# A change to a kernel

A Trainium2 kernel in Tile. Each change is traced through the code before it is run; then its result is given, and at the end why.

## The kernel

This version passes the check below. Lines that stand in the diff are not repeated here, as marked.

~~~python
from collections import defaultdict
from contextlib import ExitStack
import concourse.bass as bass
import concourse.tile as tile
from concourse import mybir
from concourse.masks import make_identity
from concourse._compat import with_exitstack
F32 = mybir.dt.float32
I32 = mybir.dt.int32
AF = mybir.ActivationFunctionType
ALU = mybir.AluOpType
AX = mybir.AxisListType
PSUM = bass.MemoryType.PSUM
DRAM = bass.MemoryType.DRAM
@with_exitstack
def kernel_body(
    ctx: ExitStack,
    tc: tile.TileContext,
    x: bass.AP,
    src: bass.AP,
    mask: bass.AP,
    wqT: bass.AP,
    bq: bass.AP,
    wkT: bass.AP,
    bk: bass.AP,
    wvT: bass.AP,
    bv: bass.AP,
    lut: bass.AP,
    gate_idxT: bass.AP,
    up_idxT: bass.AP,
    down_idxT: bass.AP,
    out: bass.AP,
):
    nc = tc.nc
    P = 128
    B, C, T = x.shape
    HEADS, D = 16, 16
    LUT = lut.shape[0]
    INTER = gate_idxT.shape[1]
    NEG = 1.0e6
    EPS = 1e-5
    QK = 0.25
    NCH = T // P
    NCC = C // P
    NK = B * NCC
# ... lines 46 to 63 stand in the diff
    nc.vector.memset(eps, EPS)
    lut_b = cpool.tile([P, LUT], F32, tag="lut", name="lut_b")
    lut_x = cpool.tile([P, LUT // 2], I32, tag="lutx", name="lut_x")
    wg = wpool.tile([P, NH, INTER], F32, tag="wg", name="wg")
    wu = wpool.tile([P, NH, INTER], F32, tag="wu", name="wu")
    x2_d = [dpool.tile([P, T], F32, tag=f"x2_{k}", name=f"x2_{k}") for k in range(NK)]
    def row_stats(pool, mv, xt, name):
        st = pool.tile([P, 6], F32, tag="bn", name=f"bn_{name}")
        nc.vector.bn_stats(st, xt)
        nc.vector.bn_aggr(mv, st)
    def row_rstd(mv, rstd, nmr):
        nc.scalar.activation(rstd, mv[:, :, 1], AF.Sqrt, bias=eps)
        nc.vector.reciprocal(rstd, rstd)
        nc.vector.scalar_tensor_tensor(nmr, mv[:, :, 0], -1.0, rstd, ALU.mult, ALU.mult)
    lut_i = lut_b.bitcast(I32)
    def look_up(pool, dst, it, name):
        rows, n = it.shape
        v = nc.vector
        def new(tag):
            return pool.tile([P, n], I32, tag=tag, name=f"{tag}_{name}")[:rows]
        m, ops = [], []
        def low():
            m.append(new("b0"))
            v.tensor_scalar(m[0], it, 31, 31, ALU.logical_shift_left, ALU.arith_shift_right)
        def bit(i):
            m.append(new(f"b{i}"))
            v.tensor_scalar(m[i], it, 1 << i, None, ALU.bitwise_and)
        ops.append(low)
        for i in range(1, 4):
            ops.append(lambda i=i: bit(i))
        d = dst.bitcast(I32)
        got = {}
        def leaf(k, to):
            a, c = lut_x[:rows, k : k + 1], lut_i[:rows, 2 * k : 2 * k + 1]
            v.tensor_scalar(to, m[0], a, c, ALU.bitwise_and, ALU.bitwise_xor)
            got[k] = to
        def join(level, k, k2):
            v.copy_predicated(got[k], m[level], got[k2])
        ops.append(lambda: leaf(0, d))
        ops.append(lambda: leaf(1, new("ta")))
        ops.append(lambda: join(1, 0, 1))
        ops.append(lambda: leaf(2, new("tb")))
        ops.append(lambda: leaf(3, new("ta")))
        ops.append(lambda: join(1, 2, 3))
        ops.append(lambda: join(2, 0, 2))
        ops.append(lambda: leaf(4, new("tb")))
        ops.append(lambda: leaf(5, new("ta")))
        ops.append(lambda: join(1, 4, 5))
        ops.append(lambda: leaf(6, new("tc")))
        ops.append(lambda: leaf(7, new("ta")))
        ops.append(lambda: join(1, 6, 7))
        ops.append(lambda: join(2, 4, 6))
        ops.append(lambda: join(3, 0, 4))
        return ops
    xTs = {}
    def load_x2(pool, n, t):
        xt = pool.tile([P, T], F32, tag="x2", name=f"x2_{n}_{t}", bufs=4)
        nc.sync.dma_start(xt, x2_d[4 * n + t])
        return xt
    def prep_stats(pool, n):
        mv = pool.tile([P, 4, 2], F32, tag="mv", name=f"mv_{n}")
        rstd = pool.tile([P, 4], F32, tag="rs", name=f"rs_{n}")
        nmr = pool.tile([P, 4], F32, tag="nr", name=f"nr_{n}")
        xts = [load_x2(pool, n, t) for t in range(4)]
        for t in range(4):
            row_stats(pool, mv[:, t, :], xts[t], f"f{n}_{t}")
        row_rstd(mv, rstd, nmr)
        xTs[n] = xpool.tile([P, NH, 4 * P], F32, tag="xT", name=f"xT_{n}")
        xns = {}
        def norm(t):
            xns[t] = pool.tile([P, T], F32, tag="xn2", name=f"xn2_{n}_{t}", bufs=2)
            nc.vector.tensor_scalar(
# ... lines 136 to 142 stand in the diff
                    pt[:, h * P : (h + 1) * P], xn[:, h * P : (h + 1) * P], ident
                )
            nc.scalar.copy(
                xTs[n][:, :, t * P : (t + 1) * P], pt.rearrange("p (h r) -> p h r", r=P)
            )
        return norm, turn
    with ExitStack() as att:
        ac = att.enter_context(tc.tile_pool(name="att_const", bufs=1))
        p1 = att.enter_context(tc.tile_pool(name="att1", bufs=1))
        p2 = att.enter_context(tc.tile_pool(name="att2", bufs=2))
        pp = att.enter_context(tc.tile_pool(name="att_p", bufs=3))
        lp = att.enter_context(tc.tile_pool(name="lookup", bufs=1))
# ... lines 155 to 168 stand in the diff
        nmr1 = ac.tile([P, NK], F32, tag="nmr1", name="nmr1")
# ... lines 170 to 195 stand in the diff
        def norm1(b, eng):
            xn = inp[b][1]
            for o in range(NCC):
                i = b * NCC + o
                eng.tensor_scalar(
# ... lines 201 to 589 stand in the diff
    ("ctx_2048", False),
    ("mask_Bx1x2048_fk1", False),
    ("L0_xattn_Wq", True),
    ("L0_xattn_bq", False),
    ("L0_xattn_Wk", True),
    ("L0_xattn_bk", False),
    ("L0_xattn_Wv", True),
    ("L0_xattn_bv", False),
    ("L0_ffn_lut", False),
    ("L0_ffn_gate_idx", True),
    ("L0_ffn_up_idx", True),
    ("L0_ffn_down_idx", True),
]
_OUTS = [((16, 256, 512), "float32")]
def kernel(**inputs):
    import numpy as _np
    import concourse.bacc as _bacc
    import concourse.tile as _tile
    from concourse import mybir as _mybir
    from concourse.bass_utils import run_bass_kernel_spmd as _run
    nc = _bacc.Bacc("TRN2", target_bir_lowering=False, num_devices=1)
    arrays, args = {}, []
    for name, turned in _INS:
        a = _np.asarray(inputs[name])
        a = _np.ascontiguousarray(a.T if turned else a)
        arrays[f"in_{name}_dram"] = a
        args.append(
            nc.dram_tensor(
                f"in_{name}_dram", a.shape, _mybir.dt.from_np(a.dtype), kind="ExternalInput"
            ).ap()
        )
    for i, (shape, dtype) in enumerate(_OUTS):
        dt = _mybir.dt.from_np(_np.dtype(dtype))
        args.append(nc.dram_tensor(f"out_{i}_dram", shape, dt, kind="ExternalOutput").ap())
    with _tile.TileContext(nc) as tc:
        kernel_body(tc, *args)
    r = _run(nc, [arrays], core_ids=[0])
    return r.results[0]["out_0_dram"]
~~~

## The check

Each version is built for the chip and then run in the instruction-level simulator with its race detector on. The run must end, and the outputs must be finite and agree with the reference within bounds. A version can fail by a data race, a semaphore race, a deadlock, NaN or inf, wrong values, a read of memory that it has not written, or a refusal by the build. The simulator fills memory that was never written with NaN and refuses most reads of bytes that still belong to an earlier tile. Tile gives a tile its slot at its first write; tiles of one tag take their slots in the order in which the code first writes them, while other ready work may be reordered; a deadlock over slots is found when the kernel is built.

## Change 1, to the kernel above

~~~diff
--- before.py
+++ after.py
@@ -46,18 +46,17 @@
     NU = 2 * NK
     NH = T // P
     NO = (INTER + P - 1) // P
-    AHEAD = 14
-    NSTEP = 8 * NU
+    AHEAD = 7
+    NSTEP = NCH * NU
     PIECE = INTER // 4
     ctx.enter_context(tc.manual_schedule())
     cpool = ctx.enter_context(tc.tile_pool(name="const", bufs=1))
     wpool = ctx.enter_context(tc.tile_pool(name="ffnw", bufs=1))
     rpool = ctx.enter_context(tc.tile_pool(name="res", bufs=2))
-    xpool = ctx.enter_context(tc.tile_pool(name="xT", bufs=2))
+    xpool = ctx.enter_context(tc.tile_pool(name="xT", bufs=3))
     dpool = ctx.enter_context(tc.tile_pool(name="dram", bufs=1, space=DRAM))
-    ps_sc = ctx.enter_context(tc.tile_pool(name="ps_sc", bufs=6, space=PSUM))
-    ps_pv = ctx.enter_context(tc.tile_pool(name="ps_pv", bufs=1, space=PSUM))
-    ps_m = ctx.enter_context(tc.tile_pool(name="ps_m", bufs=1, space=PSUM))
+    ps_a = ctx.enter_context(tc.tile_pool(name="ps_a", bufs=2, space=PSUM))
+    ps_b = ctx.enter_context(tc.tile_pool(name="ps_b", bufs=4, space=PSUM))
     ident = cpool.tile([P, P], F32, tag="ident", name="ident")
     make_identity(nc, ident)
     eps = cpool.tile([P, 1], F32, tag="eps", name="eps")
@@ -136,7 +135,7 @@
                 xns[t], xts[t], rstd[:, t : t + 1], nmr[:, t : t + 1], ALU.mult, ALU.add
             )
         def turn(t):
-            pt = ps_m.tile([P, 512], F32, tag="m", name=f"pt_{n}_{t}")
+            pt = ps_b.tile([P, 512], F32, tag="b", name=f"pt_{n}_{t}")
             xn = xns.pop(t)
             for h in range(NH):
                 nc.tensor.transpose(
@@ -155,14 +154,14 @@
         wq = ac.tile([P, NCC, C], F32, tag="wq", name="wq")
         wk = ac.tile([P, NCC, C], F32, tag="wk", name="wk")
         wv = ac.tile([P, NCC, C], F32, tag="wv", name="wv")
-        bqc = ac.tile([P, NCC], F32, tag="bqc", name="bqc")
-        bkc = ac.tile([P, NCC], F32, tag="bkc", name="bkc")
         bvb = ac.tile([P, C], F32, tag="bvb", name="bvb")
-        mrow = ac.tile([B * NCH, P], F32, tag="mrow", name="mrow")
-        mcol = ac.tile([P, B * NCH], F32, tag="mcol", name="mcol")
+        rows = ac.tile([B * NCH + 2 * NCC, P], F32, tag="rows", name="rows")
+        cols = ac.tile([P, B * NCH + 2 * NCC], F32, tag="cols", name="cols")
+        bqc = cols[:, B * NCH : B * NCH + NCC]
+        bkc = cols[:, B * NCH + NCC : B * NCH + 2 * NCC]
         mrows = ac.tile([P, T], F32, tag="mrows", name="mrows")
         mq16, mk16 = mrows[0:B], mrows[32 : 32 + B]
-        zeros, ones = mrows[64:65], mrows[96:97]
+        zeros, ones = mrows[64:80], mrows[96:104]
         mcomp = ac.tile([P, B, 32], F32, tag="mcomp", name="mcomp")
         mv1 = ac.tile([P, NK, 2], F32, tag="mv1", name="mv1")
         rstd1 = ac.tile([P, NK], F32, tag="rstd1", name="rstd1")
@@ -170,26 +169,24 @@
         qps = [ac.tile([P, T], F32, tag=f"qp{i}", name=f"qp{i}") for i in range(4)]
         kps = [ac.tile([P, T], F32, tag=f"kp{i}", name=f"kp{i}") for i in range(4)]
         vas = [ac.tile([P, NCH, HEADS, 32], F32, tag=f"va{i}", name=f"va{i}") for i in range(2)]
-        def four(row):
-            return row.rearrange("p (o t) -> p o t", o=1).to_broadcast([1, 4, T])
-        def x_of(b):
-            return x[b].rearrange("(o p) t -> p o t", p=P)
-        def load_xs(b):
-            xs = p2.tile([P, NCC, T], F32, tag="xs", name=f"xs_{b}", bufs=2)
-            nc.sync.dma_start(xs, x_of(b))
-            return xs
-        def stats1(b, xs):
+        qds = [dpool.tile([8, 32, T], F32, tag=f"qd{i}", name=f"qd{i}") for i in range(2)]
+        kds = [dpool.tile([8, 32, T], F32, tag=f"kd{i}", name=f"kd{i}") for i in range(2)]
+        def eight(row):
+            return row.rearrange("p (o t) -> p o t", o=1).to_broadcast([1, 8, T])
+        def stats1(b):
             for o in range(NCC):
-                row_stats(p2, mv1[:, b * NCC + o, :], xs[:, o, :], f"a{b}_{o}")
+                xs = rpool.tile([P, T], F32, tag="x2", name=f"xs_{b}_{o}", bufs=4)
+                nc.sync.dma_start(xs, x[b, o * P : (o + 1) * P, :])
+                row_stats(p2, mv1[:, b * NCC + o, :], xs, f"a{b}_{o}")
         def rstd1_of(lo, hi):
             at = slice(lo * NCC, hi * NCC)
             row_rstd(mv1[:, at, :], rstd1[:, at], nmr1[:, at])
         inp = {}
         def load_b(b):
+            xn = p2.tile([P, NCC, T], F32, tag="xn", name=f"xn_{b}")
+            nc.sync.dma_start(xn, x[b].rearrange("(o p) t -> p o t", p=P))
             cx = p2.tile([P, NCC, T], F32, tag="ctx", name=f"ctx_{b}")
             nc.sync.dma_start(cx, src[b].rearrange("(o p) t -> p o t", p=P))
-            xn = p2.tile([P, NCC, T], F32, tag="xn", name=f"xn_{b}")
-            nc.sync.dma_start(xn, x_of(b))
             mb = p2.tile([P, T], F32, tag="mb", name=f"mb_{b}")
             nc.sync.dma_start(mb, mask[b, 0].partition_broadcast(P))
             inp[b] = (cx, xn, mb)
@@ -201,389 +198,376 @@
                     xn[:, o, :], xn[:, o, :], rstd1[:, i : i + 1], nmr1[:, i : i + 1],
                     ALU.mult, ALU.add,
                 )
+        nc.gpsimd.memset(zeros, 0.0)
+        nc.gpsimd.memset(ones, 1.0)
+        nc.gpsimd.dma_start(
+            rows[0 : B * NCH], mask.rearrange("b o (c p) -> (b o c) p", p=P)
+        )
+        for i, w in enumerate((bq, bk)):
+            at = B * NCH + NCC * i
+            nc.gpsimd.dma_start(rows[at : at + NCC], w.rearrange("(o p) -> o p", p=P))
+        nc.gpsimd.dma_start(mq16, mask[:, 0, :])
+        nc.gpsimd.dma_start(mk16, mask[:, 0, :])
         load_b(0)
-        nc.scalar.dma_start(wk, wkT.rearrange("(o p) n -> p o n", p=P))
-        nc.scalar.dma_start(wq, wqT.rearrange("(o p) n -> p o n", p=P))
-        nc.scalar.dma_start(bqc, bq.rearrange("(o p) -> p o", p=P))
-        nc.scalar.dma_start(bkc, bk.rearrange("(o p) -> p o", p=P))
-        nc.scalar.dma_start(mq16, mask[:, 0, :])
-        nc.scalar.dma_start(mk16, mask[:, 0, :])
-        nc.scalar.dma_start(mrow, mask.rearrange("b o (c p) -> (b o c) p", p=P))
-        nc.scalar.dma_start(wv, wvT.rearrange("(o p) n -> p o n", p=P))
-        nc.scalar.dma_start(bvb, bv.partition_broadcast(P))
-        nc.scalar.dma_start(lut_b, lut.partition_broadcast(P))
+        nc.sync.dma_start(wk, wkT.rearrange("(o p) n -> p o n", p=P))
+        nc.sync.dma_start(wq, wqT.rearrange("(o p) n -> p o n", p=P))
+        for i in range(2):
+            for d in (qds[i], kds[i]):
+                nc.sync.dma_start(
+                    d[:, 16:32, :].rearrange("h r t -> r h t"),
+                    zeros.rearrange("r (o t) -> r o t", o=1).to_broadcast([16, 8, T]),
+                )
+            nc.sync.dma_start(kds[i][:, 17, :], ones)
+        nc.sync.dma_start(wv, wvT.rearrange("(o p) n -> p o n", p=P))
+        nc.sync.dma_start(bvb, bv.partition_broadcast(P))
+        nc.sync.dma_start(lut_b, lut.partition_broadcast(P))
+        for t in vas:
+            nc.gpsimd.memset(t, 1.0)
         for h in range(8):
             nc.gpsimd.dma_start(
                 mcomp[16 * h : 16 * (h + 1)], mask[:, 0, :].rearrange("b (a f) -> a b f", f=32)
             )
-        nc.gpsimd.memset(zeros, 0.0)
-        nc.gpsimd.memset(ones, 1.0)
-        for t in kps + qps:
-            nc.gpsimd.memset(t, 0.0)
-        for t in kps:
-            nc.gpsimd.dma_start(t[17 : P : 32, :], four(ones))
-        for t in vas:
-            nc.gpsimd.memset(t, 1.0)
-        stats1(0, inp[0][1])
+        for o in range(NCC):
+            row_stats(p2, mv1[:, o, :], inp[0][1][:, o, :], f"a0_{o}")
         rstd1_of(0, 1)
         norm1(0, nc.vector)
-        nc.vector.tensor_scalar(bqc, bqc, QK, None, ALU.mult)
         nc.vector.tensor_scalar(mq16, mq16, NEG, None, ALU.mult)
         nc.vector.tensor_scalar(mk16, mk16, -1.0, None, ALU.add)
-        even, odd = lut_i.rearrange("p (k two) -> p two k", two=2)[:, 0], lut_i.rearrange(
-            "p (k two) -> p two k", two=2
-        )[:, 1]
-        nc.vector.tensor_tensor(lut_x, even, odd, ALU.bitwise_xor)
-        pm = ps_m.tile([P, 512], F32, tag="m", name="pmcol")
-        nc.tensor.transpose(pm[:, : B * NCH], mrow, ident[: B * NCH, : B * NCH])
-        nc.scalar.copy(mcol, pm[:, : B * NCH])
-        nat, mbank = {}, {}
-        def project(k, which, o):
+        pc = ps_b.tile([P, 512], F32, tag="b", name="pcols")
+        n = B * NCH + 2 * NCC
+        nc.tensor.transpose(pc[:, :n], rows, ident[:n, :n])
+        nc.vector.tensor_copy(cols, pc[:, :n])
+        nc.vector.tensor_scalar(bqc, bqc, QK, None, ALU.mult)
+        def lut_diff():
+            pairs = lut_i.rearrange("p (k two) -> p two k", two=2)
+            nc.vector.tensor_tensor(lut_x, pairs[:, 0], pairs[:, 1], ALU.bitwise_xor)
+        nat = {}
+        def project(k, which):
             b, oc = divmod(k, NCC)
             cx, xn, mb = inp[b]
             w, src_t = (wk, cx) if which == "k" else (wq, xn)
-            if o == 0:
-                mbank[0] = ps_m.tile([P, 512], F32, tag="m", name=f"p{which}_{k}")
-            nc.tensor.matmul(
-                mbank[0], w[:, o, oc * P : (oc + 1) * P], src_t[:, o, :],
-                start=(o == 0), stop=(o == NCC - 1),
-            )
-            if o == NCC - 1:
-                t = p1.tile([P, T], F32, tag=f"nat{which}", name=f"nat{which}_{k}")
-                if which == "k":
-                    nc.scalar.activation(t, mbank[0], AF.Identity, bias=bkc[:, oc : oc + 1])
-                else:
-                    nc.scalar.activation(
-                        t, mbank[0], AF.Identity, bias=bqc[:, oc : oc + 1], scale=QK
-                    )
-                nc.gpsimd.tensor_tensor(t, t, mb, ALU.mult)
-                nat[which, k] = t
-        def spread(k, e):
+            ps = ps_b.tile([P, 512], F32, tag="b", name=f"p{which}_{k}")
+            for o in range(NCC):
+                nc.tensor.matmul(
+                    ps, w[:, o, oc * P : (oc + 1) * P], src_t[:, o, :],
+                    start=(o == 0), stop=(o == NCC - 1),
+                )
+            t = p1.tile([P, T], F32, tag=f"nat{which}", name=f"nat{which}_{k}")
+            if which == "k":
+                nc.scalar.activation(t, ps, AF.Identity, bias=bkc[:, oc : oc + 1])
+            else:
+                nc.scalar.activation(t, ps, AF.Identity, bias=bqc[:, oc : oc + 1], scale=QK)
+            nc.gpsimd.tensor_tensor(t, t, mb, ALU.mult)
+            nat[which, k] = t
+        def send(k, which):
+            b = k // NCC
+            d, m16 = (kds, mk16) if which == "k" else (qds, mq16)
+            nc.sync.dma_start(d[k % 2][:, 16, :], eight(m16[b : b + 1]))
+            nc.sync.dma_start(d[k % 2][:, 0:16, :], nat.pop((which, k)))
+        def fetch(k, e):
             i = 2 * (k % 2) + e
-            b = k // NCC
-            for which, tiles, m16 in (("k", kps, mk16), ("q", qps, mq16)):
-                f = nat[which, k]
-                for j in range(4):
-                    at = 32 * j + 16 * e
-                    nc.sync.dma_start(tiles[i][32 * j : 32 * j + 16, :], f[at : at + 16, :])
-                nc.sync.dma_start(tiles[i][16 : P : 32, :], four(m16[b : b + 1]))
-                if e == 1:
-                    nat.pop((which, k))
-            nc.sync.dma_start(qps[i][17 : P : 32, :], four(zeros))
+            for d, tiles in ((kds, kps), (qds, qps)):
+                nc.sync.dma_start(tiles[i], d[k % 2].rearrange("(j e) r t -> e j r t", e=2)[e])
         def project_v(k, i):
             b, half = divmod(k, 2)
             cx = inp[b][0]
             c = 2 * half + i
-            if i == 0:
-                mbank[0] = ps_m.tile([P, 512], F32, tag="m", name=f"pv_{b}_{half}")
-            ps = mbank[0]
+            ps = ps_b.tile([P, 512], F32, tag="b", name=f"pv_{b}_{c}")
             for o in range(NCC):
                 nc.tensor.matmul(
-                    ps[:, i * C : (i + 1) * C], cx[:, o, c * P : (c + 1) * P], wv[:, o, :],
+                    ps[:, :C], cx[:, o, c * P : (c + 1) * P], wv[:, o, :],
                     start=(o == 0), stop=(o == NCC - 1),
                 )
-            if i == 1:
-                vt = p1.tile([P, 2, C], F32, tag="vt", name=f"vt_{b}_{half}")
-                nc.scalar.copy(vt, ps.rearrange("p (c n) -> p c n", n=C))
-                va = vas[b % 2]
-                for cc in range(2):
-                    nc.gpsimd.tensor_tensor(vt[:, cc], vt[:, cc], bvb, ALU.add)
-                for cc in range(2):
-                    c = 2 * half + cc
-                    m = mcol[:, b * NCH + c : b * NCH + c + 1]
-                    v4 = vt[:, cc].rearrange("p (h e d) -> p e h d", e=2, d=D)
-                    a4 = va[:, c].rearrange("p (h e) d -> p e h d", e=2)
-                    for e in range(2):
-                        nc.gpsimd.tensor_scalar(
-                            a4[:, e, :, 16 * e : 16 * e + 16], v4[:, e], m, None, ALU.mult
+            vt = p2.tile([P, C], F32, tag="vt", name=f"vt_{b}_{c}")
+            nc.scalar.copy(vt, ps[:, :C])
+            nc.gpsimd.tensor_tensor(vt, vt, bvb, ALU.add)
+            v4 = vt.rearrange("p (h e d) -> p e h d", e=2, d=D)
+            a4 = vas[b % 2][:, c].rearrange("p (h e) d -> p e h d", e=2)
+            m = cols[:, b * NCH + c : b * NCH + c + 1]
+            for e in range(2):
+                nc.gpsimd.tensor_scalar(
+                    a4[:, e, :, 16 * e : 16 * e + 16], v4[:, e], m, None, ALU.mult
+                )
+        nms, pts, us = {}, {}, {}
+        def scores(sa, sb):
+            ua, ca = divmod(sa, NCH) if sa is not None else (None, None)
+            ub, cb = divmod(sb, NCH) if sb is not None else (None, None)
+            if ca == 0:
+                nms[ua] = p2.tile([P, 4, NCH], F32, tag="nm", name=f"nm_{ua}")
+            if sb is not None:
+                pts[sb] = pp.tile([P, 4, T], F32, tag="pt", name=f"pt_{ub}_{cb}")
+            pairs = []
+            for half in range(2):
+                pa = None
+                pbs = {}
+                if sa is not None:
+                    pa = ps_a.tile([P, 2, 512], F32, tag="a", name=f"pa_{ua}_{ca}_{half}")
+                for jj in range(2):
+                    if sa is not None:
+                        j = 2 * half + jj
+                        at = slice(32 * j, 32 * j + 32)
+                        nc.tensor.matmul(
+                            pa[:, jj, :], qps[ua % 4][at, ca * P : (ca + 1) * P],
+                            kps[ua % 4][at, :], start=True, stop=True,
                         )
-        nms, pts, accs, us = {}, {}, {}, {}
-        def quad(a, p):
-            prods = []
-            half = p % 2 if a is None else a % 2
-            if a is not None:
-                u, r = divmod(a, 8)
-                c = r // 2
-                if r == 0:
-                    nms[u] = p2.tile([P, NCH, 4], F32, tag="nm", name=f"nm_{u}")
-                qp, kp = qps[u % 4], kps[u % 4]
-                for jj in range(2):
-                    j = 2 * half + jj
-                    prods.append((jj, "a", u, c, j, qp, kp))
-            if p is not None:
-                u, r = divmod(p, 8)
-                c = r // 2
-                qp, kp = qps[u % 4], kps[u % 4]
-                ph = 1 - (p % 2)
-                if r % 2 == 0:
-                    pts[u, c] = pp.tile([P, 4, T], F32, tag="pt", name=f"pt_{u}_{c}")
-                for jj in range(2):
-                    prods.append((jj, "b", u, c, 2 * ph + jj, qp, kp))
-            prods.sort(key=lambda w: (w[0], w[1]))
-            made = []
-            for jj, kind, u, c, j, qp, kp in prods:
-                ps = ps_sc.tile([P, 512], F32, tag="sc", name=f"p{kind}_{u}_{c}_{j}")
-                w, m = (qp, kp) if kind == "a" else (kp, qp)
-                r = 32 * j
-                nc.tensor.matmul(
-                    ps, w[r : r + 32, c * P : (c + 1) * P], m[r : r + 32, :],
-                    start=True, stop=True,
-                )
-                made.append((kind, u, c, j, ps))
-            for kind, u, c, j, ps in made:
-                if kind == "a":
+                    if sb is not None:
+                        j = 2 * (1 - half) + jj
+                        at = slice(32 * j, 32 * j + 32)
+                        pb = ps_b.tile([P, 512], F32, tag="b", name=f"pb_{ub}_{cb}_{j}")
+                        nc.tensor.matmul(
+                            pb, kps[ub % 4][at, cb * P : (cb + 1) * P],
+                            qps[ub % 4][at, :], start=True, stop=True,
+                        )
+                        pbs[j] = pb
+                pairs.append((half, pa, pbs))
+            for half, pa, pbs in pairs:
+                if pa is not None:
                     nc.vector.tensor_reduce(
-                        nms[u][:, c, j : j + 1], ps, AX.X, ALU.max, negate=True
+                        nms[ua][:, 2 * half : 2 * half + 2, ca], pa, AX.X, ALU.max, negate=True
                     )
-                else:
-                    nc.scalar.activation(pts[u, c][:, j, :], ps, AF.Exp)
+                for j, pb in pbs.items():
+                    nc.scalar.activation(pts[sb][:, j, :], pb, AF.Exp)
         def turn_max(u):
-            ps = ps_m.tile([P, 512], F32, tag="m", name=f"pmx_{u}")
-            nm = nms.pop(u).rearrange("p c j -> p (c j)")
+            ps = ps_b.tile([P, 512], F32, tag="b", name=f"pmx_{u}")
+            nm = nms.pop(u).rearrange("p j c -> p (j c)")
             nc.tensor.transpose(ps[: 4 * NCH, :P], nm, ident)
             mx = p2.tile([4 * NCH, P], F32, tag="mx", name=f"mx_{u}")
             nc.scalar.copy(mx, ps[: 4 * NCH, :P])
-            for c in range(NCH):
-                nc.sync.dma_start(
-                    qps[u % 4][17 : P : 32, c * P : (c + 1) * P], mx[4 * c : 4 * c + 4, :]
-                )
-        def apply_v(u, c):
+            nc.sync.dma_start(
+                qps[u % 4][17 : P : 32, :].rearrange("j (c t) -> j c t", t=P), mx
+            )
+        def apply_v(u, half):
             k, e = divmod(u, 2)
             b, oc = divmod(k, NCC)
-            va = vas[b % 2]
-            if c == 0:
-                accs[u] = ps_pv.tile([P, 512], F32, tag="pv", name=f"pv_{u}")
-            pt = pts.pop((u, c))
-            for j in range(4):
-                nc.tensor.matmul(
-                    accs[u][32 * j : 32 * j + 32, :], va[:, c, 8 * oc + 2 * j + e, :], pt[:, j, :],
-                    start=(c == 0), stop=(c == NCH - 1),
-                )
-            if c == NCH - 1:
-                us[u] = rpool.tile([P, T], F32, tag=f"us{e}", name=f"us_{u}")
-                nc.scalar.copy(us[u], accs.pop(u))
+            ps = ps_b.tile([P, 512], F32, tag="b", name=f"pv_{u}_{half}")
+            for i in range(2):
+                c = 2 * half + i
+                pt = pts.pop(NCH * u + c)
+                for j in range(4):
+                    nc.tensor.matmul(
+                        ps[32 * j : 32 * j + 32, :], vas[b % 2][:, c, 8 * oc + 2 * j + e, :],
+                        pt[:, j, :], start=(i == 0), stop=(i == 1),
+                    )
+            us[u, half] = rpool.tile([P, T], F32, tag=f"us{half}", name=f"us_{u}_{half}", bufs=3 - 2 * half)
+            nc.scalar.copy(us[u, half], ps)
         dens, rbs = {}, {}
+        def add_halves(u):
+            a, b = us[u, 0], us.pop((u, 1))
+            nc.gpsimd.tensor_tensor(a, a, b, ALU.add)
         def take_sums(k, e):
             if e == 0:
-                dens[k] = rpool.tile([P, 32], F32, tag="den", name=f"den_{k}")
-            for j in range(4):
-                d = dens[k][32 * j + 16 * e : 32 * j + 16 * e + 16, :]
-                at = 32 * j + 16 * (1 - e)
-                s = us[2 * k + e][at : at + 1, :]
-                nc.sync.dma_start(d, s.rearrange("p (a f) -> p a f", f=32))
+                dens[k] = p2.tile([P, 32], F32, tag="den", name=f"den_{k}")
+            s = us[2 * k + e, 0][16 * (1 - e) : P : 32, :]
+            nc.sync.dma_start(
+                dens[k][64 * e : 64 * e + 64, :], s.rearrange("j (a f) -> j a f", f=32)
+            )
         def merge(k):
-            b = us.pop(2 * k + 1)
+            a, b = us[2 * k, 0], us.pop((2 * k + 1, 0))
             for j in range(4):
                 at = slice(32 * j + 16, 32 * j + 32)
-                nc.sync.dma_start(us[2 * k][at, :], b[at, :])
+                nc.sync.dma_start(a[at, :], b[at, :])
         def invert(k):
             d = dens[k]
             nc.vector.reciprocal(d, d)
             nc.vector.tensor_tensor(d, d, mcomp[:, k // NCC, :], ALU.mult)
         def send_sums(k):
-            dd = dpool.tile([8, T], F32, tag=f"dd{k % 2}", name=f"dd_{k}")
-            nc.sync.dma_start(dd.rearrange("h (a f) -> (h a) f", f=32), dens.pop(k))
-            rbs[k] = dd
+            d = dens.pop(k)
+            rd = dpool.tile([8, T], F32, tag=f"rd{k % 2}", name=f"rd_{k}")
+            for e in range(2):
+                nc.sync.dma_start(
+                    rd.rearrange("(j e) t -> e j t", e=2)[e], d[64 * e : 64 * e + 64, :]
+                )
+            rbs[k] = rd
         def spread_sums(k):
-            rb = rpool.tile([P, T], F32, tag="rb", name=f"rb_{k}")
+            rb = rpool.tile([P, T], F32, tag="rb", name=f"rb_{k}", bufs=1)
             nc.sync.dma_start(
-                rb,
-                rbs[k].rearrange("h (o t) -> h o t", o=1).to_broadcast([8, 16, T]),
+                rb, rbs[k].rearrange("h (o t) -> h o t", o=1).to_broadcast([8, 16, T])
             )
             b, oc = divmod(k, NCC)
-            xr = rpool.tile([P, T], F32, tag="xr", name=f"xr_{k}")
+            xr = rpool.tile([P, T], F32, tag="xr", name=f"xr_{k}", bufs=1)
             nc.sync.dma_start(xr, x[b, oc * P : (oc + 1) * P, :])
             rbs[k] = (rb, xr)
         def finish_rows(k):
             rb, xr = rbs.pop(k)
-            u = us.pop(2 * k)
+            u = us.pop((2 * k, 0))
             nc.gpsimd.tensor_tensor(u, u, rb, ALU.mult)
             nc.gpsimd.tensor_tensor(u, u, xr, ALU.add)
             nc.sync.dma_start(x2_d[k], u)
-        lumps, after = {}, defaultdict(list)
+        lumps, after = defaultdict(list), defaultdict(list)
+        for u in range(NU):
+            lumps[4 * u + 2].append(lambda u=u: apply_v(u, 0))
+            lumps[4 * u + 4].append(lambda u=u: apply_v(u, 1))
+            after[4 * u + 5].append(lambda u=u: add_halves(u))
         for k in range(NK):
-            t = 16 * k
-            for i, s in enumerate((t - 31, t - 29)):
-                lumps[s] = lambda k=k, i=i: project(k, "k", i)
-            for i, s in enumerate((t - 25, t - 23)):
-                lumps[s] = lambda k=k, i=i: project(k, "q", i)
-            for i, s in enumerate((t - 19, t - 17)):
-                lumps[s] = lambda k=k, i=i: project_v(k, i)
-            lumps[t - 5] = lambda k=k: turn_max(2 * k)
-            lumps[t + 5] = lambda k=k: turn_max(2 * k + 1)
-            after[t - 21].append(lambda k=k: spread(k, 0))
-            after[t - 16].append(lambda k=k: spread(k, 1))
-            after[t + 10].append(lambda k=k: take_sums(k, 0))
-            after[t + 18].append(lambda k=k: (take_sums(k, 1), merge(k)))
-            after[t + 21].append(lambda k=k: invert(k))
-            after[t + 22].append(lambda k=k: send_sums(k))
-            after[t + 24].append(lambda k=k: spread_sums(k))
-            after[t + 27].append(lambda k=k: finish_rows(k))
+            t = 8 * k
+            lumps[t - 17].append(lambda k=k: project(k, "k"))
+            lumps[t - 13].append(lambda k=k: project(k, "q"))
+            lumps[t - 15].append(lambda k=k: project_v(k, 0))
+            lumps[t - 11].append(lambda k=k: project_v(k, 1))
+            lumps[t - 3].append(lambda k=k: turn_max(2 * k))
+            lumps[t + 1].append(lambda k=k: turn_max(2 * k + 1))
+            after[t - 15].append(lambda k=k: send(k, "k"))
+            after[t - 12].append(lambda k=k: send(k, "q"))
+            after[t - 10].append(lambda k=k: fetch(k, 0))
+            after[t - 8].append(lambda k=k: fetch(k, 1))
+            after[t + 6].append(lambda k=k: take_sums(k, 0))
+            after[t + 10].append(lambda k=k: (take_sums(k, 1), merge(k)))
+            after[t + 12].append(lambda k=k: invert(k))
+            after[t + 13].append(lambda k=k: send_sums(k))
+            after[t + 14].append(lambda k=k: spread_sums(k))
+            after[t + 16].append(lambda k=k: finish_rows(k))
         for b in range(1, B):
-            after[max(-33, 32 * b - 52)].append(lambda b=b: load_b(b))
-            after[32 * b - 40].append(lambda b=b: norm1(b, nc.gpsimd))
-        xss = {}
-        for n, b in enumerate(range(1, B)):
-            s = -31 + 2 * n if b < 4 else 8 * (b - 4)
-            after[s - 4].append(lambda b=b: xss.update({b: load_xs(b)}))
-            after[s].append(lambda b=b: stats1(b, xss.pop(b)))
+            after[16 * b - 26].append(lambda b=b: load_b(b))
+            after[16 * b - 19].append(lambda b=b: norm1(b, nc.gpsimd))
+            after[-14 + b if b < 4 else 4 * (b - 4)].append(lambda b=b: stats1(b))
         for lo, hi in ((1, 4), (4, 10), (10, B)):
-            s = -26 if lo == 1 else 8 * (hi - 4) - 6
+            s = -10 if lo == 1 else 4 * (hi - 4) - 3
             after[s].append(lambda lo=lo, hi=hi: rstd1_of(lo, hi))
+        after[-10].append(lut_diff)
         pieces = [
             (w, idx, h, k)
             for k in range(4)
             for w, idx in ((wg, gate_idxT), (wu, up_idxT))
             for h in range(NH)
         ]
-        def load_piece(i):
+        EARLY = 24
+        its = {}
+        def load_piece(pool, i):
             w, idx, h, k = pieces[i]
-            it = lp.tile([P, PIECE], I32, tag="idx", name=f"idx_{i}", bufs=2)
+            it = pool.tile([P, PIECE], I32, tag="idx", name=f"idx_{i}", bufs=2)
             nc.sync.dma_start(it, idx[h * P : (h + 1) * P, k * PIECE : (k + 1) * PIECE])
-            return it
-        its = {}
-        def piece_ops(i):
-            w, idx, h, k = pieces[i]
-            return look_up(lp, w[:, h, k * PIECE : (k + 1) * PIECE], its[i], f"{i}")
-        def next_piece(i):
-            if i + 1 < len(pieces):
-                its[i + 1] = load_piece(i + 1)
-        queue = []
-        state = {"piece": 0, "ops": []}
-        def fill_step(credit):
-            spent = state.get("over", 0.0)
-            while spent < credit:
-                if not state["ops"]:
-                    i = state["piece"]
-                    if i >= len(pieces):
-                        break
-                    if i not in its:
-                        its[i] = load_piece(i)
-                    state["ops"] = piece_ops(i)
-                    next_piece(i)
-                    state["piece"] = i + 1
-                state["ops"].pop(0)()
-                spent += LOOKUP_US
-            state["over"] = spent - credit
-        LOOKUP_US = 0.33
-        its[0] = load_piece(0)
-        first = min(after)
-        last_event = max(after)
-        total_steps = NSTEP + 2
+            its[i] = it
+        def lookups(pool, lo, hi):
+            load_piece(pool, lo)
+            for i in range(lo, hi):
+                w, idx, h, k = pieces[i]
+                ops = look_up(pool, w[:, h, k * PIECE : (k + 1) * PIECE], its.pop(i), f"{i}")
+                if i + 1 < hi:
+                    load_piece(pool, i + 1)
+                for op in ops:
+                    op()
+                    yield
+        early = lookups(lp, 0, EARLY)
         blocks = {}
-        for s in range(first, total_steps):
-            a = s + AHEAD
-            a = a if 0 <= a < NSTEP else None
-            p = s if 0 <= s < NSTEP else None
-            if a is not None or p is not None:
-                quad(a, p)
-            if s >= 2 and s % 2 == 0:
-                u, r = divmod(s - 2, 8)
-                if u < NU:
-                    apply_v(u, r // 2)
-            if s in lumps:
-                lumps.pop(s)()
+        for s in range(min(min(after), min(lumps)), NSTEP + 2):
+            sa = s + AHEAD if 0 <= s + AHEAD < NSTEP else None
+            sb = s if 0 <= s < NSTEP else None
+            if sa is not None or sb is not None:
+                scores(sa, sb)
+            for fn in lumps.pop(s, ()):
+                fn()
             for fn in after.pop(s, ()):
                 fn()
-            if s >= -14:
-                fill_step(0.39)
-            if s in (NSTEP - 34, NSTEP - 18):
-                n = (s - NSTEP + 34) // 16
+            if s >= -AHEAD:
+                for _ in range(2 if s % 8 else 1):
+                    next(early, None)
+            if s in (NSTEP - 17, NSTEP - 9):
+                n = (s - NSTEP + 17) // 8
                 blocks[n] = prep_stats(rpool, n)
-            if NSTEP - 32 <= s < NSTEP:
-                n, t2 = divmod(s - NSTEP + 32, 16)
-                if t2 in (0, 6, 8, 12):
-                    blocks[n][0]((0, 6, 8, 12).index(t2))
-                if t2 in (1, 7, 9, 13):
-                    blocks[n][1]((1, 7, 9, 13).index(t2))
+            if s >= NSTEP - 16:
+                n, t2 = divmod(s - NSTEP + 16, 8)
+                if n < 2:
+                    if t2 % 2 == 0:
+                        blocks[n][0](t2 // 2)
+                    else:
+                        blocks[n][1](t2 // 2)
+        for s in sorted(lumps):
+            for fn in lumps[s]:
+                fn()
         for s in sorted(after):
             for fn in after[s]:
                 fn()
-        fill_step(1e9)
+        for _ in early:
+            pass
     with ExitStack() as ffn:
         wd_pool = ffn.enter_context(tc.tile_pool(name="wd", bufs=1))
         lp = ffn.enter_context(tc.tile_pool(name="lookup2", bufs=1))
         f1 = ffn.enter_context(tc.tile_pool(name="ffn1", bufs=1))
-        f2 = ffn.enter_context(tc.tile_pool(name="ffn2", bufs=2))
         wd = wd_pool.tile([P, NO, T], F32, tag="wd", name="wd")
         nblocks = NK // 4
+        FIRST = 3
         def rows_of(o):
             return min(P, INTER - o * P)
-        dops, dits = [], {}
-        def load_d(o):
-            it = lp.tile([P, T], I32, tag="idxd", name=f"idx_d{o}", bufs=2)
-            rows = rows_of(o)
-            nc.sync.dma_start(it[:rows], down_idxT[o * P : o * P + rows, :])
-            dits[o] = it[:rows]
-        load_d(0)
-        left = {"o": 0}
-        def fill_d(n):
-            for _ in range(n):
-                if not dops:
-                    o = left["o"]
-                    if o >= NO:
-                        return
-                    dops.extend(look_up(lp, wd[: rows_of(o), o, :], dits[o], f"d{o}"))
-                    if o + 1 < NO:
-                        load_d(o + 1)
-                    left["o"] = o + 1
-                dops.pop(0)()
-        hts = {}
-        def gate_up(n, between=None):
-            xT = xTs.pop(n)
-            hts[n] = []
+        def lookups_d():
             for o in range(NO):
                 rows = rows_of(o)
-                at = slice(o * P, o * P + rows)
-                pg = ps_sc.tile([P, 512], F32, tag="sc", name=f"pg_{n}_{o}")
-                pu = ps_sc.tile([P, 512], F32, tag="sc", name=f"pu_{n}_{o}")
-                for ps, w in ((pg, wg), (pu, wu)):
-                    for h in range(NH):
-                        nc.tensor.matmul(
-                            ps[:rows], w[:, h, at], xT[:, h, :],
-                            start=(h == 0), stop=(h == NH - 1),
-                        )
-                sg = f2.tile([P, 4 * P], F32, tag="sg", name=f"sg_{n}_{o}")
-                nc.scalar.activation(sg[:rows], pg[:rows], AF.Silu)
-                ht = f1.tile([P, 4 * P], F32, tag="ht", name=f"ht_{n}_{o}", bufs=2 * NO + 2)
-                nc.vector.tensor_tensor(ht[:rows], sg[:rows], pu[:rows], ALU.mult)
-                hts[n].append((ht, rows))
-                if between is not None:
-                    between(o)
-        def down(n, between=None):
+                it = lp.tile([P, T], I32, tag="idx", name=f"idx_d{o}", bufs=2)
+                nc.sync.dma_start(it[:rows], down_idxT[o * P : o * P + rows, :])
+                for op in look_up(lp, wd[:rows, o, :], it[:rows], f"d{o}"):
+                    op()
+                    yield
+        hts = {n: [] for n in range(nblocks)}
+        def gate_up(n, o):
+            rows = rows_of(o)
+            at = slice(o * P, o * P + rows)
+            ps = ps_a.tile([P, 2, 512], F32, tag="a", name=f"pgu_{n}_{o}")
+            for i, w in enumerate((wg, wu)):
+                for h in range(NH):
+                    nc.tensor.matmul(
+                        ps[:rows, i, :], w[:, h, at], xTs[n][:, h, :],
+                        start=(h == 0), stop=(h == NH - 1),
+                    )
+            sg = rpool.tile([P, 4 * P], F32, tag="us0", name=f"sg_{n}_{o}", bufs=3)
+            nc.scalar.activation(sg[:rows], ps[:rows, 0, :], AF.Silu)
+            ht = f1.tile([P, 4 * P], F32, tag="ht", name=f"ht_{n}_{o}", bufs=FIRST * NO + 2)
+            nc.vector.tensor_tensor(ht[:rows], sg[:rows], ps[:rows, 1, :], ALU.mult)
+            hts[n].append((ht, rows))
+        def down(n):
             hs = hts.pop(n)
-            xrs = [load_x2(f2, n, t) for t in range(4)]
+            xrs = []
             for t in range(4):
-                po = ps_sc.tile([P, 512], F32, tag="sc", name=f"po_{n}_{t}")
+                xrs.append(f1.tile([P, T], F32, tag="xd", name=f"xd_{n}_{t}", bufs=2))
+                nc.sync.dma_start(xrs[t], x2_d[4 * n + t])
+                po = ps_b.tile([P, 512], F32, tag="b", name=f"po_{n}_{t}")
                 for o, (ht, rows) in enumerate(hs):
                     nc.tensor.matmul(
                         po, ht[:rows, t * P : (t + 1) * P], wd[:rows, o, :],
                         start=(o == 0), stop=(o == NO - 1),
                     )
-                ob = f2.tile([P, T], F32, tag="ob", name=f"ob_{n}_{t}", bufs=3)
+                ob = rpool.tile([P, T], F32, tag=("rb", "xr")[t % 2], name=f"ob_{n}_{t}", bufs=1)
                 nc.vector.tensor_tensor(ob, po, xrs[t], ALU.add)
                 b, o = divmod(4 * n + t, NCC)
                 nc.sync.dma_start(out[b, o * P : (o + 1) * P, :], ob)
         def preparing(n):
-            if n >= nblocks:
-                return None
             fn = {}
-            def between(o):
-                if o == 1:
+            def at(i):
+                if n >= nblocks:
+                    return
+                if i == 0:
                     fn["norm"], fn["turn"] = prep_stats(rpool, n)
-                if o in (2, 4, 6, 8):
-                    fn["norm"](o // 2 - 1)
-                if o in (3, 5, 7, 9):
-                    fn["turn"](o // 2 - 1)
-            return between
-        gate_up(0, lambda o: fill_d(10))
-        prep2 = preparing(2)
-        gate_up(1, lambda o: (fill_d(10), prep2(o)))
-        fill_d(1000)
-        down(0)
-        down(1)
-        for n in range(2, nblocks):
-            gate_up(n, preparing(n + 1))
+                elif 1 <= i <= 8:
+                    fn["turn" if i % 2 == 0 else "norm"]((i - 1) // 2)
+            return at
+        late = lookups(lp, EARLY, len(pieces))
+        late_d = lookups_d()
+        def fill(n):
+            for _ in range(n):
+                if next(late, 1) == 1:
+                    next(late_d, None)
+        prep = preparing(2)
+        for i in range(9):
+            prep(i)
+        for o in range(NO):
+            for n in range(FIRST):
+                gate_up(n, o)
+                fill(11)
+        for _ in late:
+            pass
+        for _ in late_d:
+            pass
+        for n in range(FIRST):
+            xTs.pop(n)
+        prep = preparing(FIRST)
+        for n in range(FIRST):
+            down(n)
+            for i in range(3 * n, 3 * n + 3):
+                prep(i)
+        for n in range(FIRST, nblocks):
+            prep = preparing(n + 1)
+            for o in range(NO):
+                gate_up(n, o)
+                prep(o)
+            xTs.pop(n)
             down(n)
 _INS = [
     ("x", False),
~~~

### Trace

1. Hunks in order.
- Constants and pools: `AHEAD = 7`, `NSTEP = NCH * NU`, xT bufs 3, PSUM becomes `ps_a` (2 bufs) and `ps_b` (4 bufs).
- `turn`: bank tag "b".
- Constants: `rows`/`cols` replace mrow, mcol, bqc, bkc; `zeros`, `ones` grow to 16 and 8 rows; DRAM tiles `qds`, `kds`; `stats1` loads into rpool tag "x2".
- Attention: setup DMAs, `project`, `send`, `fetch`, `project_v`, `scores`, `turn_max`, `apply_v` in halves, sums, step tables, lookup generators.
- FFN: `FIRST = 3`, interleaved gate_up, tags us0/rb/xr reused, `ht` bufs FIRST*NO+2, new `xd`.

2. Sizes: the output and transposes give B=16, C=256, T=512, so NCC=2, NCH=4, NK=32, NU=64, NSTEP=256. PSUM: `ps_a` tile [P,2,512] F32 is 4 KiB, two banks, times 2 is four; `ps_b` has four. Total is eight of eight.

3. Does SBUF hold? INTER is not printed. The old `between` ran its last turn at o=9, so NO is at least 10. Take NO=11, INTER=1364 as a trial. The FFN phase in bytes: const about 640; wg and wu 2*21824=43648; xT 24576; rpool about 24832 (x2 8192, xn2 4096, us0 6144, us1 2048, rb 2048, xr 2048, small tiles 256); wd 22528; lookup2 9*2048=18432; ht 35*2048=71680; xd 4096. The sum is 210432. The Trainium skill's SBUF page leaves about 208 KiB = 212992. INTER=1408 adds 1408 bytes and gives 211840, which still fits. NO=12 would not fit; the value is unseen. Attention: 640+43648+24576+24832, ac 45344, p1 4096, p2 about 24000, pp 24576, lookup 12384, about 204100. It fits. The margin in the FFN phase stays a risk.

4. Setup operands. `rows` has 64+4=68 rows: mask fills 0–63, bq 64–65, bk 66–67, so all are written before the transpose with `ident[:n, :n]`. `bqc` is columns 64–65 and `bkc` 66–67, matching order (bq, bk). bqc is scaled after the copy. The memsets start at partitions 64 and 96 and do not overlap mq16 (0–15) or mk16 (32–47).

5. Are the DRAM staging tiles fully written before `fetch`? Rows 16–31 get zeros as r,h,t on both sides ([16,8,512]); kds row 17 gets ones; `send` fills row 16 and rows 0–15. The nat row order is 16h+r, equal to h,r. `fetch` takes heads 2j+e into partitions 32j+r, just as the removed `spread` did at 32*j+16*e. q row 17 arrives as zero, which pass a needs, and `turn_max` overwrites it. These overlapping writes are ordered by Tile dependencies. Closed.

6. Timing for chunk k, t=8k: k projection t-17, sent t-15; q t-13, sent t-12; fetch t-10 and t-8. Next write of the same qds parity is at t+1. natk has one slot: next use t-9, sent before. For u=2k, pass a runs 4u-7..4u-4, `turn_max` at t-3, pass b from 4u. For u=2k+1, pass a ends at t, `turn_max` t+1, pass b t+4. Reuse of qps[u%4]: u-4 ends pass b at 8k-13 for e=0 and 8k-9 for e=1; fetches come at 8k-10 and 8k-8. All are later than the last read.

7. Does `turn_max` place values properly? nm is `p j c`, so mx row is 4j+c; the destination `j (c t) -> j c t` walks partitions 17+32j in dim 0, then c, then t. Dim 0 alone steps partitions. The counts are 4*4*128 against 16*128. The removed code already moved tiles between differently factored shapes, such as [8,16,T] into [128,T].

8. `scores`: pa holds two row tiles j, each in its own bank; every pb is its own bank. `tensor_reduce` of [P,2,512] along X gives [P,2] for `nms[ua][:, 2*half:2*half+2, ca]`. A step takes four ps_b tiles, and the four Exp reads of the preceding step free them; lump tiles are each read immediately. PE and ACT meet them in one order, so no cycle shows.

9. `apply_v`: at s=4u+2, after scores, pt 4u, 4u+1, 4u+2 are alive, three of three; half 0 frees two. At 4u+4, pt 4u+2, 4u+3, 4u+4 are alive, again three. The last is u=63, s=256, inside range up to 257. Each quadrant has its own start at i=0; the Trainium skill's PSUM page has groups in different quadrants of a bank independent.

10. Does us0 with three slots deadlock? us[2k,0] lives t+2 to t+16, us[2k+1,0] t+6 to t+10, us[2k+2,0] from t+10, us[2k+3,0] from t+14. At t+10 the previous us[2k-2,0] ended at t+8, so three are alive; at t+14 us[2k+1,0] has gone, so three. This fits only if a freed slot is taken whichever one it is; strict rotation would make us[2k+3,0] wait for us[2k,0]. Tile allocates slots from a free pool at first write, so us[2k+1,0]'s slot serves. us1: written 4u+4, consumed 4u+5, one slot.

11. Sums: even halves are added at t+5 and read at t+6; odd at t+9 and read at t+10. The row 16*(1-e) is the ones column, since va data sits at 16e. dens partition is 64e+16j+a; mcomp repeats every 16 partitions, so the multiply matches. `send_sums` writes head 2j+e. rb is written t+14, read t+16, next written t+22. Leftover events from 258 on are drained in order.

12. Inputs: load_b at 16b-26, norm1 16b-19, first k projection 16b-17, q 16b-13. ctx of b-2 was last read at 16b-35. vas[b%2] is first rewritten at 16b-15 and b-2's last apply is 16b-16. Stats for b=1..3 at -13..-11, rstd -10; b=4..9 at 0..20, rstd 21; b=10..15 at 24..44, rstd 45. All precede norm1.

13. Lookups: `lut_diff` at -10 precedes the first early op at -7. EARLY=24 covers column pieces k=0..2. gate_up at o=7 may touch the last quarter, but `fill(11)` after each of 21 earlier calls gives 231 ops against 8*15=120, so those columns are written first in code order. wd is completed by `for _ in late_d` before `down`.

14. FFN slots: xT_0..2 occupy three slots; xT_3 is prepared only after all gate_up reads of the first three. ht needs 33 of 35 there. Later `preparing` needs i=0..8, within NO of at least 10. x2_d chunks for block 0 (s=239) and block 1 (247) were stored far earlier. The x2 slots for block 1 free at s=246. Each product has one PSUM input.

15. Weighing: no access is found without its writer or its free slot. The riskiest new access is the us0 reuse at t+14, closed by `merge` at `after[t + 10]` releasing us[2k+1,0], with the FFN space total second. The forecast is a pass.

Verdict before the run: it passes the check (chance of passing: 77 in 100).

### Result

The version passed the check. It also gave the right result on a Trainium2 chip.

## Why change 1 passed

A near version deadlocked:

~~~text
DeadlockException: Deadlock detected!
Tile us_3_0_1005 (needed by I-1006, InstTensorCopy from kernel.py::352) is waiting for a slot of tag 'us0' of pool 'res' (bufs=2); all of that tag's slots are held by us_0_0_524, us_2_0_840.
Tile pb_3_3_1_1032 (needed by I-1033, InstMatmult from kernel.py::317) is waiting for a slot of tag 'b' of pool 'ps_b' (bufs=4); all of that tag's slots are held by pb_3_3_0_1029, pb_3_3_2_1022, pb_3_3_3_1025, pv_3_0_996.
If the tiles on a line above must be live at the same time, raise bufs= for their tag or give some of them another tag.
  line 608, in kernel: with _tile.TileContext(nc) as tc:
~~~

From that version to this one:

~~~diff
--- before.py
+++ after.py
@@ -349,5 +349,5 @@
                         pt[:, j, :], start=(i == 0), stop=(i == 1),
                     )
-            us[u, half] = rpool.tile([P, T], F32, tag=f"us{half}", name=f"us_{u}_{half}")
+            us[u, half] = rpool.tile([P, T], F32, tag=f"us{half}", name=f"us_{u}_{half}", bufs=3 - 2 * half)
             nc.scalar.copy(us[u, half], ps)
         dens, rbs = {}, {}
@@ -508,5 +508,5 @@
                         start=(h == 0), stop=(h == NH - 1),
                     )
-            sg = rpool.tile([P, 4 * P], F32, tag="us0", name=f"sg_{n}_{o}")
+            sg = rpool.tile([P, 4 * P], F32, tag="us0", name=f"sg_{n}_{o}", bufs=3)
             nc.scalar.activation(sg[:rows], ps[:rows, 0, :], AF.Silu)
             ht = f1.tile([P, 4 * P], F32, tag="ht", name=f"ht_{n}_{o}", bufs=FIRST * NO + 2)
@@ -525,5 +525,5 @@
                         start=(o == 0), stop=(o == NO - 1),
                     )
-                ob = rpool.tile([P, T], F32, tag="us1", name=f"ob_{n}_{t}")
+                ob = rpool.tile([P, T], F32, tag=("rb", "xr")[t % 2], name=f"ob_{n}_{t}", bufs=1)
                 nc.vector.tensor_tensor(ob, po, xrs[t], ALU.add)
                 b, o = divmod(4 * n + t, NCC)
~~~

Nearest break: tag `us0`. The code orders three live tiles. In step s=10 `apply_v(2, 0)` writes us_2_0 while us_0_0 (held until `finish_rows(0)` at s=16) and us_1_0 (released by `merge(0)` at s=10) live. In s=14 us_3_0 joins us_0_0 and us_2_0. `bufs=3 - 2 * half` gives three slots to half 0.

The near version left `us0` at the pool's 2, and its message names this trio: us_3_0_1005 waits while us_0_0_524 and us_2_0_840 hold both slots. Its copy thus cannot empty pv_3_0_996, which with three `pb` tiles fills `ps_b`, so pb_3_3_1_1032 (s=15) has no bank. Likely, as the message does not name it, `finish_rows(0)` sits on GpSimd behind the multiply of `project(4, "k")` from s=15, which needs the stuck TensorE; us_0_0 then never frees.

The deciding rule comes from the code and the message: a tag needs as many slots as the most tiles that the code has live at once, each counted from its first write to its last use, where the release of the tiles that hold its slots sits behind work that needs the waiting engine. One slot for half 1 suffices, since `add_halves` consumes us[u, 1] at 4u+5, before the next write at 4u+8.

The trace in hindsight. The forecast was right. Steps 10 and 15 decided it: step 10 counted three live `us0` tiles at t+10 and at t+14, the latter being the trio in the near version's message, and step 15 named `merge` as the release. Step 13 is false in "8*15=120": `look_up` appends 4 bit ops and 15 leaf or join ops, so 8*19=152; 231 still covers it. Step 6 puts the next write of the same `qds` parity at t+1; that is the `kds` write of `send(k + 2, "k")`, and `qds` follows at t+4, so its conclusion stands. The pass settles step 3's space doubt, which rested on a guessed INTER, and step 10's doubt about strict rotation, since us[2k+3,0] did get the slot freed by us[2k+1,0].

To carry over. When a producer is retimed and its tiles live across several steps, list first write and last use of each tile of the tag and compare the peak with `bufs`, including tiles whose release sits behind work that needs the waiting engine.
